# A change to a kernel

A Trainium2 kernel in Tile for eight cores. Each change is traced through the code before it is run; then its result is given, and at the end why.

## The inputs

From the reference program:

~~~python
kernel_name = 'mk_adaln_d2_jaxref_r8_e6a54d'
~~~

The reference program's inputs, by name, type and shape, before any split over the cores:

~~~text
L0_attn_x: bfloat16 [8, 512, 128]
L0_attn_W_qkv: bfloat16 [128, 384]
L0_attn_b_qkv: bfloat16 [384]
L0_attn_W_out: bfloat16 [128, 128]
L0_attn_b_out: bfloat16 [128]
L0_ffn_gate_w: bfloat16 [8, 128]
L0_ffn_rms_w: bfloat16 [128]
L0_ffn_W1: bfloat16 [8, 352, 128]
L0_ffn_W2: bfloat16 [8, 352, 128]
L0_ffn_W3: bfloat16 [8, 128, 352]
L0_c: bfloat16 [8, 128]
L0_wmod: bfloat16 [128, 768]
L1_attn_Wq: bfloat16 [128, 128]
L1_attn_bq: bfloat16 [128]
L1_attn_Wk: bfloat16 [128, 128]
L1_attn_bk: bfloat16 [128]
L1_attn_Wv: bfloat16 [128, 1024]
L1_attn_bv: bfloat16 [1024]
L1_attn_gamma: bfloat16 [128]
L1_attn_beta: bfloat16 [128]
L1_ffn_w_gate: bfloat16 [352, 128]
L1_ffn_w_up: bfloat16 [352, 128]
L1_ffn_w_down: bfloat16 [128, 352]
L1_c: bfloat16 [8, 128]
L1_wmod: bfloat16 [128, 768]
~~~

## The kernel

This version passes the check below. Parts that the changes do not touch are left out, as marked.

~~~python
import contextlib
import math
import ml_dtypes
import numpy as np
import concourse.bass as bass
from concourse import mybir
BF = mybir.dt.bfloat16
FH = mybir.dt.float16
F32 = mybir.dt.float32
U16 = mybir.dt.uint16
I32 = mybir.dt.int32
ALU = mybir.AluOpType
# ... lines 13 to 24 left out
class Sched:
    LAT = {"D": {"D": 0.13, "T": 0.16, "A": 0.18, "P": 0.16}, "T": {"T": 0.05, "D": 0.22, "A": 0.22, "P": 0.25},
           "A": {"A": 0.1, "D": 0.2, "T": 0.2, "P": 0.2}, "P": {"P": 0.11, "D": 0.12, "T": 0.15, "A": 0.15}}
# ... lines 28 to 34 left out
    def add(self, gen, prio=0.0, t=0.0, bias=0.0):
        self.chains.append({"g": gen, "prio": prio, "end": t, "base": t, "eng": None, "op": None, "n": len(self.chains), "bias": bias})
    def _advance(self, c):
        while True:
# ... lines 39 to 54 left out
            elif op[0] == "rel":
# ... lines 56 to 59 left out
    def run(self):
        while self.chains:
            best, progress = None, False
            for c in list(self.chains):
# ... lines 64 to 89 left out
                key = (min(start + c["prio"] * dur, ready + 4.0) - c["bias"], c["n"])
# ... lines 91 to 95 left out
            _, c, start, ready = best
# ... lines 97 to 112 left out
def D(n, x=1, ptr=0):
    return ("D", n / (960.0 * x) + 0.066 + 0.06 * ptr)
def T(n, m=0):
    return ("T", n / 1200.0 + 0.02 + 0.11 * m)
def A(n):
    return ("A", n * 0.000833 + 0.055)
def P(n, ns=2.3):
    return ("P", n * ns / 1000.0 + 0.09)
# ... lines 121 to 156 left out
class K:
    def __init__(self, tc, ins, outs):
        self.tc, self.nc, self.ins, self.outs = tc, tc.nc, ins, outs
    def load(self):
        nc, ins, cp = self.nc, self.ins, self.cp
        v, gp, sc, sy = nc.vector, nc.gpsimd, nc.scalar, nc.sync
        ident_np, rows_np, sel_np = _constants()
        T = lambda shape, dt, name: cp.tile(shape, dt, name=name)
# ... lines 165 to 178 left out
        sc.activation(warm[:], warm[:], ACT.Tanh)
        self.wgu = T([128, 2, 3, 128], BF, "wgu")
        self.wdn = T([128, 384], BF, "wdn")
        gp.memset(self.wgu[:, :, 2, :], 0.0)
        gp.memset(self.wdn[:, 352:384], 0.0)
        self.mhalf = T([128, 4], F32, "mhalf")
        gp.memset(self.mhalf[:], -0.5)
# ... lines 186 to 197 left out
        for _ in range(9):
# ... lines 199 to 201 left out
        sc.dma_start(out=self.c[:, 0:1], in_=ins["L0_c"][:, :].flatten().rearrange("(p f) -> p f", f=1))
        sc.dma_start(out=self.wmod[:, 0, :], in_=ins["L0_wmod"][:, :])
# ... lines 204 to 221 left out
        for a, nm in enumerate(("L1_ffn_w_gate", "L1_ffn_w_up")):
            sy.dma_start(out=self.wgu[:, a, 0:2, :], in_=ins[nm][0:256, :].rearrange("(j p) d -> p j d", p=128))
            sy.dma_start(out=self.wgu[0:96, a, 2, :], in_=ins[nm][256:352, :])
        sy.dma_start(out=self.wdn[:, 0:352], in_=ins["L1_ffn_w_down"][:, :])
# ... lines 226 to 238 left out
        for nm, t in (("L0_ffn_W1", self.w1T), ("L0_ffn_W2", self.w2T)):
            src = ins[nm][:, :, :].rearrange("e n d -> (e n) d")
            sy.dma_start_transpose(out=t[:].rearrange("p (o j) d -> p o (j d)", o=1), in_=src)
# ... lines 242 to 252 left out
    def silu_c(self, l):
        v, sc = self.nc.vector, self.nc.scalar
        th = self.wp.tile([128, 1], F32, name="th_c")
        c = self.c[:, l:l + 1]
        yield A(50)
        sc.activation(th[:], c, ACT.Tanh, scale=0.5)
        s2 = self.wp.tile([128, 1], F32, name="s2_c")
        yield D(1)
        v.scalar_tensor_tensor(s2[:], th[:], 1.0, c, op0=ALU.add, op1=ALU.mult)
        yield D(1)
        v.tensor_scalar(self.scb[:, l:l + 1], s2[:], 0.5, None, op0=ALU.mult)
    def modulation(self):
        nc, cp = self.nc, self.cp
        yield "wait", "c0"
        yield from self.silu_c(0)
# ... lines 268 to 280 left out
        yield "rel", "M"
        yield "set", "mod"
    def modulation_bc(self, l, c0, n, plan):
        nc, cp = self.nc, self.cp
        v, sc = nc.vector, nc.scalar
# ... lines 286 to 288 left out
        nc.tensor.matmul(ps[:, 0:128 * n], lhsT=self.scb[:, l:l + 1].to_broadcast([128, 128]), rhs=self.wmod[:, l, 128 * c0:128 * (c0 + n)], start=True, stop=True)
        raws = []
        for j, (kind, name) in enumerate(plan):
            src = ps[:, 128 * j:128 * j + 128]
            t = cp.tile([128, 128], F32, name=name)
            setattr(self, name, t)
            if l:
                yield par(D(128)) if j else D(128)
                if kind == "plain":
                    v.tensor_copy(t[:], src)
                elif kind == "plus1":
                    v.tensor_scalar(t[:], src, 1.0, None, op0=ALU.add)
            else:
                yield par(A(128)) if j else A(128)
                if kind == "plain":
                    sc.copy(t[:], src)
                elif kind == "plus1":
                    sc.activation(t[:], src, ACT.Identity, bias=1.0)
            if kind == "gate":
                raw = self.wp.tile([128, 128], F32, name="gate_r")
                if l:
                    v.tensor_scalar(raw[:], src, 2.0, None, op0=ALU.mult)
                else:
                    sc.activation(raw[:], src, ACT.Identity, scale=2.0)
                raws.append((raw, t))
        yield "rel", "M"
# ... lines 315 to 323 left out
    def modulation_bc0(self):
        yield "wait", "scb0", "wmod0", "wout"
        yield from self.modulation_bc(0, 2, 4, [("gate", "ga0"), ("plain", "sb0"), ("plus1", "cb0"), ("gate", "gb0")])
        gp, cp = self.nc.gpsimd, self.cp
        self.woutg = cp.tile([128, 128], FH, name="woutg")
        yield P(128)
        gp.tensor_tensor(self.woutg[:], self.wout[:], self.ga0[:], op=ALU.mult)
        self.bor = cp.tile([128, 4, 128], FH, name="bor")
        yield P(128)
        gp.tensor_tensor(self.bor[:, 0, :], self.bout[:], self.ga0[:], op=ALU.mult)
        yield P(384, 1.2)
        gp.tensor_copy(self.bor[:, 1:4, :], self.bor[:, 0:1, :].to_broadcast([128, 3, 128]))
        yield "set", "bc0"
    def modulation_bc1(self):
        yield "wait", "c1"
        yield from self.silu_c(1)
        yield from self.modulation_bc(1, 0, 4, [("plain", "sa1"), ("plus1", "ca1"), ("gate", "ga1"), ("plain", "sb1")])
        yield from self.modulation_bc(1, 4, 2, [("plus1", "cb1"), ("gate", "gb1")])
        yield "set", "bc1"
    def rstd(self, dst, var, eps, scale=None):
        gp = self.nc.gpsimd
        n = var.shape[-1]
        yield P(20)
        gp.tensor_scalar(dst, var, 1.0 if scale is None else scale, eps, op0=ALU.mult, op1=ALU.add)
        yield ("P", 0.35 + 0.16 * n)
        gp.tensor_tensor(dst, dst, self.mhalf[:, 0:n], op=ALU.pow)
    def stats(self, src, nt, name):
# ... lines 351 to 353 left out
        for t in range(nt):
            yield par(D(128)) if t else D(128)
            v.bn_stats(st[:, t, :], src[:, t, :])
# ... lines 357 to 361 left out
    def normalize(self, dst, src, mv, rs, nt):
        for t in range(nt):
            yield par(D(128, 2, 1)) if t else D(128, 2, 1)
            self.nc.vector.tensor_scalar(dst[:, t, :], src[:, t, :], mv[:, t, 0:1], rs[:, t:t + 1], op0=ALU.subtract, op1=ALU.mult)
    def mod_ln(self, out, src, nt, scale, shift, name, eps=1e-5):
        v = self.nc.vector
        mv, rs = yield from self.stats(src, nt, name)
        yield from self.rstd(rs[:], mv[:, :, 1], eps)
        tmp = self.wp.tile([128, nt, 128], F32, name="mln" + name)
        for t in range(nt):
            yield par(D(128, 1, 1))
            v.scalar_tensor_tensor(tmp[:, t, :], src[:, t, :], mv[:, t, 0:1], scale[:], op0=ALU.subtract, op1=ALU.mult)
        for t in range(nt):
            yield par(D(128, 1, 1)) if t else D(128, 1, 1)
            v.scalar_tensor_tensor(out[:, t, :], tmp[:, t, :], rs[:, t:t + 1], shift[:], op0=ALU.mult, op1=ALU.add)
    def tposes(self, src, nt, in_o=False):
        ps = self.psO.tile([128, 1024], FH, name="psO") if in_o else self.psM.tile([128, 1024], FH, name="psM")
        for t in range(nt):
            self.nc.tensor.transpose(ps[:, 128 * t:128 * t + 128], src[:, t, :], self.identf[:])
# ... lines 381 to 401 left out
    def l0_tri(self):
        gp = self.nc.gpsimd
        yield P(512, 0.5)
        gp.memset(self.tri[:], 1.0)
        yield ("P", 0.58)
# ... lines 407 to 409 left out
        cp = self.cp
# ... lines 411 to 419 left out
    def l0_ln(self, hf):
# ... lines 421 to 424 left out
        mv, rs = yield from self.stats(xs, 2, "a")
        yield from self.rstd(rs[:], mv[:, :, 1], 1e-5)
        n = self.wp.tile([128, 2, 128], FH, name="n0")
        yield from self.normalize(n, xs, mv, rs, 2)
        yield "wait", "identf"
        slot = "O" if hf else "M"
# ... lines 431 to 436 left out
        yield "rel", slot
        yield "set", "hT%d" % hf
    def l0_qk(self, hf, g):
# ... lines 440 to 448 left out
        if hf == 0 and g == 0:
            yield A(256)
# ... lines 451 to 457 left out
        yield "rel", "M"
        yield "set", "qk%d%d" % (hf, g)
    def l0_v(self, hf):
# ... lines 461 to 468 left out
        yield "rel", "M"
        yield "set", "v0%d" % hf
    def l0_S(self, hf, pr, rnd):
        nc = self.nc
        sc, gp, te = nc.scalar, nc.gpsimd, nc.tensor
        q0 = 256 * hf
        g, i0 = pr // 2, 2 * (pr % 2)
# ... lines 476 to 480 left out
        yield "acq", "S"
        yield "acq", "P%d" % n
        yield T(n, 1)
        S = self.psS.tile([128, 2, 512], F32, name="psS")
        for j in range(2):
            p0 = 32 * (i0 + j)
            for b in range(2):
# ... lines 488 to 491 left out
                if diag:
                    te.matmul(S[:, j, col:col + 128], lhsT=qk[p0:p0 + 24, 1, 128 * kt:128 * kt + 128], rhs=qk[p0:p0 + 24, 0, qs:qs + 128], start=True, stop=True)
                    col, qs, qn = col + 128, qs + 128, qn - 128
                if qn:
                    te.matmul(S[:, j, col:col + qn], lhsT=qk[p0:p0 + 16, 1, 128 * kt:128 * kt + 128], rhs=qk[p0:p0 + 16, 0, qs:qs + qn], start=True, stop=True)
# ... lines 497 to 500 left out
        yield A(2 * n + (112 if hf == 0 and g == 0 else 0))
        P_ = self.pp.tile([128, 2, n], BF, name="P0" if diag else "P1", bufs=5 if diag else 8)
        sc.activation(P_[:], S[:, :, 0:n], ACT.Exp, scale=isc)
        self.P0[hf, pr, rnd] = P_
        yield "rel", "S"
        if pr == 7 and hf == 1:
            yield "set", "exp%d" % rnd
        if diag:
            db = P_[:].rearrange("p h (b q) -> p h b q", q=128)[:, :, 0:3:2, :]
            if hf:
# ... lines 511 to 513 left out
                yield "set", "P%d%d%d" % (hf, pr, rnd)
                return
            yield ("P", 0.58)
            gp.affine_select(out=db, in_=db, pattern=[[0, 2], [0, 2], [1, 128]], compare_op=ALU.is_ge, fill=0.0, base=0, channel_multiplier=-1)
        yield "set", "P%d%d%d" % (hf, pr, rnd)
    def l0_PV(self, hf):
# ... lines 520 to 522 left out
        yield "acq", "O"
        po = self.po0[hf] = self.psO.tile([128, 2, 16, 9], F32, name="psO")
        for pr in range(8):
            ptiles = {}
            for rnd in range(hf + 1):
                yield "wait", "P%d%d%d" % (hf, pr, rnd)
                ptiles[rnd] = self.P0[hf, pr, rnd]
            yield T(200 if hf else 60, 1)
            for j in range(2):
                h = 2 * pr + j
                for t in range(2):
# ... lines 534 to 541 left out
                    for n, (P_, off, kt) in enumerate(blocks):
                        self.nc.tensor.matmul(po[:, t, h, :], lhsT=P_[:, j, off:off + 128], rhs=self.v0[:, kt, h, :], start=n == 0, stop=n == len(blocks) - 1)
            for rnd in range(hf + 1):
                yield "rel", "P%d" % (384 if rnd == hf else 512)
        v, te = self.nc.vector, self.nc.tensor
# ... lines 547 to 549 left out
        att = self.wp.tile([128, 2, 16, 8], FH, name="att0")
        yield D(256)
        v.tensor_tensor(att[:], po[:, :, :, 0:8], self.rinv0[:, ts, :].unsqueeze(3).to_broadcast([128, 2, 16, 8]), op=ALU.mult)
        yield "rel", "O"
# ... lines 554 to 556 left out
        ps = self.tposes(att[:].rearrange("p t h j -> p t (h j)"), 2)
# ... lines 558 to 560 left out
        yield "rel", "M"
# ... lines 562 to 569 left out
        yield "rel", "M"
        yield "set", "x1%d" % hf
    def guard(self, l, hf, hT, w, hd):
        nc = self.nc
        v, sc, te = nc.vector, nc.scalar, nc.tensor
        yield "acq", "O"
        yield T(1024)
        pt = self.psO.tile([128, 2, 256], F32, name="psO")
# ... lines 578 to 581 left out
        yield A(512)
        sc.activation(sq[:], pt[:].rearrange("p t n -> p (t n)"), ACT.Square)
# ... lines 584 to 593 left out
        te.matmul(cnt, lhsT=self.ones[:], rhs=self.ind[l][:, hf:hf + 1], start=True, stop=True)
# ... lines 595 to 604 left out
        yield "rel", "O"
# ... lines 606 to 609 left out
    def guard_l0(self, hf):
        yield "wait", "hT%d" % hf, "bqk0"
        yield from self.guard(0, hf, self.hT, self.wqkv[:, 0:256], 8)
    def guard_l1(self, hf):
        yield "wait", "xnT%d" % hf, "l1w"
        yield from self.guard(1, hf, self.xnT, self.wqk1[:].rearrange("p a n -> p (a n)"), 16)
    def branch(self, l):
# ... lines 617 to 624 left out
        yield "rel", "M"
        yield "set", "br%d" % l
    def head_masks(self):
        hm = self.xp.tile([128, 4], F32, name="ex_hm")
# ... lines 629 to 632 left out
    def exact_qk(self, w, rhs, sel):
        te = self.nc.tensor
        qk = self.xp.tile([128, 2, 512], FH, name="ex_qk")
        for a in range(2):
            te.matmul(self.exps[:], lhsT=w(a), rhs=rhs, start=True, stop=False)
            te.matmul(self.exps[:], lhsT=sel(a), rhs=self.rows[:], start=False, stop=True)
            self.nc.vector.tensor_copy(qk[:, a, :], self.exps[:])
        return qk
    def exact_probs(self, q, hm, k, mask, hd):
        nc = self.nc
        isc = 1.0 / math.sqrt(hd)
        qz = self.xp.tile([128, 128], FH, name="ex_q")
        nc.vector.tensor_scalar(qz[:], q, hm, None, op0=ALU.mult)
        nc.tensor.matmul(self.exps[:], lhsT=qz[:], rhs=k, start=True, stop=True)
        ss = self.xp.tile([128, 512], F32, name="ex_s")
        if mask is None:
            nc.vector.tensor_copy(ss[:], self.exps[:])
        else:
            nc.vector.tensor_tensor(ss[:], self.exps[:], mask, op=ALU.add)
        m = self.xp.tile([128, 1], F32, name="ex_m")
        nc.vector.tensor_reduce(m[:], ss[:], axis=AX.X, op=ALU.max)
        nc.vector.tensor_scalar(m[:], m[:], -isc, None, op0=ALU.mult)
        p = self.xp.tile([128, 512], BF, name="ex_p")
        nc.scalar.activation(p[:], ss[:], ACT.Exp, bias=m[:, 0:1], scale=isc)
        pt = self.exps[:, 0:256].bitcast(BF)
        for n in range(4):
            nc.tensor.transpose(pt[:, 128 * n:128 * n + 128], p[:, 128 * n:128 * n + 128], self.ident[:])
        PT = self.xp.tile([128, 4, 128], BF, name="ex_pt")
        nc.vector.tensor_copy(PT[:], pt.rearrange("p (n q) -> p n q", q=128))
        return PT
# ... lines 663 to 669 stand in the diff
        nc.gpsimd.affine_select(out=mask, in_=mask, pattern=[[128, 4], [-1, 512]], compare_op=ALU.is_ge, fill=-1e30, base=0, channel_multiplier=1)
        hm = self.head_masks()
        with self.tc.For_i(0, 4, 1) as g:
            qk = self.exact_qk(lambda a: self.wqk0[:, a, bass.ds(g, 1)].rearrange("p o i j -> p (o i j)"), self.hT[:], lambda a: self.sel[:, a, bass.ds(g, 1)].rearrange("p o i j -> p (o i j)"))
            with self.tc.For_i(0, 4, 1) as t:
                for i in range(4):
                    h = g * 4 + i
                    PT = self.exact_probs(qk[:, 0, bass.ds(t * 128, 128)], hm[:, i:i + 1], qk[:, 1, :], mask[:, bass.ds(t, 1), :].rearrange("p o k -> p (o k)"), 8)
                    po = self.exps[:, 256:265]
                    for kt in range(4):
                        te.matmul(po, lhsT=PT[:, kt, :], rhs=self.v0[:, kt, bass.ds(h, 1), :].rearrange("p o j -> p (o j)"), start=kt == 0, stop=kt == 3)
                    ri = self.xp.tile([128, 1], F32, name="ex_ri")
                    v.reciprocal(ri[:], po[:, 8:9])
                    v.tensor_scalar(att[:, bass.ds(t, 1), bass.ds(h, 1), :].rearrange("p o n j -> p (o n j)"), po[:, 0:8], ri[:, 0:1], None, op0=ALU.mult)
        for t in range(4):
            pa = self.exps[:, 256:320].bitcast(FH)
            te.transpose(pa, att[:, t].rearrange("p h j -> p (h j)"), self.identf[:])
            aT = self.xp.tile([128, 128], FH, name="ex_aT")
            v.tensor_scalar(aT[:], pa, self.bv0, None, op0=ALU.add)
            px = self.exps[:, 0:128]
            te.matmul(px, lhsT=aT[:], rhs=self.woutg[:], start=True, stop=False)
            te.matmul(px, lhsT=self.identf[:], rhs=self.bor[:, t, :], start=False, stop=True)
            v.tensor_copy(self.bor[:, t, :], px)
        v.memset(self.woutg[:], 0.0)
    def exact1(self):
        nc = self.nc
        v, te = nc.vector, nc.tensor
        big = self.xp.tile([128, 1024], F32, name="ex_big")
        oh = big[:, 0:544].rearrange("p (h q k) -> p h q k", h=8, q=4)
# ... lines 699 to 705 stand in the diff
                    h = g * 4 + i
                    PT = self.exact_probs(qp[:, bass.ds(qc * 128, 128)], hm[:, i:i + 1], qk[:, 1, :], None, 16)
                    po = self.exps[:, 256:273]
                    for kt in range(4):
                        te.matmul(po, lhsT=PT[:, kt, :], rhs=self.v1[:, kt, bass.ds(h, 1), :].rearrange("p o k -> p (o k)"), start=kt == 0, stop=kt == 3)
                    v.tensor_copy(oh[:, bass.ds(h, 1), bass.ds(qc, 1), :].rearrange("p o n k -> p (o n k)"), po)
        o = self.xp.tile([128, 4, 8, 17], F32, name="ex_o")
        for j in range(2):
            for c in range(2):
                for pr in range(4):
                    nc.sync.dma_start(out=o[64 * j:64 * j + 64, pr].rearrange("p (q c) k -> p c q k", c=2)[:, c], in_=oh[64 * c:64 * c + 64, 2 * pr + j])
        ri = self.xp.tile([128, 4, 8], F32, name="ex_ri1")
        v.reciprocal(ri[:], o[:, :, :, 16])
        ss = self.xp.tile([128, 512], F32, name="ex_s")
        tmp = ss[:].rearrange("p (n d) -> p n d", d=128)
        for pr in range(4):
            t = tmp[:, pr].rearrange("p (c k) -> p c k", k=16)
            v.tensor_tensor(t, o[:, pr, :, 0:16], ri[:, pr].unsqueeze(2).to_broadcast([128, 8, 16]), op=ALU.mult)
            v.tensor_tensor(tmp[:, pr], tmp[:, pr], self.ga1[:], op=ALU.mult)
        v.tensor_tensor(self.x2[:], tmp, self.x2[:], op=ALU.add)
        v.memset(self.ga1[:], 0.0)
    def moe_alloc(self):
        cp = self.cp
        self.gwT = cp.tile([128, 8], BF, name="gwT")
        self.w2x = {}
        for e in range(1, 8):
            rt, c = divmod(352 * e, 128)
            if c:
                t = cp.tile([128, 2, 128], BF, name="w2x%d" % e)
                self.nc.gpsimd.memset(t[:], 0.0)
# ... lines 736 to 740 left out
    def moe_gw(self):
# ... lines 742 to 748 left out
        yield "rel", "M"
        yield "set", "gwT"
    def moe_weights(self):
        yield "wait", "w2T"
        gp = self.nc.gpsimd
        for e in range(1, 8):
            rt, c = divmod(352 * e, 128)
            if c:
                t = self.w2x[rt][1]
                yield P(64, 1.5)
                gp.tensor_copy(t[:, 0, 0:c], self.w2T[:, rt, 0:c])
                yield P(64, 1.5)
                gp.tensor_copy(t[:, 1, c:128], self.w2T[:, rt, c:128])
        yield "set", "w2x"
    def moe_pre(self, hf):
        nc = self.nc
        v, gp, te = nc.vector, nc.gpsimd, nc.tensor
# ... lines 766 to 770 left out
        yield from self.mod_ln(h2, self.x1[:, ts, :], 2, self.cb0, self.sb0, "b")
# ... lines 772 to 777 left out
        yield from self.rstd(rr[:], ssq[:], 1e-6, scale=1.0 / 128)
# ... lines 779 to 787 left out
        yield "rel", "M"
# ... lines 789 to 799 left out
        yield "rel", "M"
# ... lines 801 to 807 left out
        yield ("P", 0.67)
# ... lines 809 to 831 left out
    def moe_xg(self, hf):
# ... lines 833 to 836 left out
        yield P(256)
        gp.tensor_tensor(tmp[:], self.h2[hf][:], self.gb0[:].unsqueeze(1).to_broadcast([128, 2, 128]), op=ALU.mult)
        yield P(256)
        gp.tensor_tensor(self.xg[:, ts, :], tmp[:], self.x1[:, ts, :], op=ALU.add)
        yield "set", "xg%d" % hf
    def moe_yTe(self, hf, ep):
        v, te = self.nc.vector, self.nc.tensor
# ... lines 844 to 849 left out
        for j in range(2):
            for t in range(2):
                te.matmul(pw[:, j, 128 * t:128 * t + 128], lhsT=wf[:, t, 2 * ep + j:2 * ep + j + 1].to_broadcast([128, 128]), rhs=self.identf[:], start=True, stop=True)
        yield D(512)
        v.tensor_tensor(self.yTe[:, 2 * ep:2 * ep + 2, cs], pw[:], self.yT[:, cs].unsqueeze(1).to_broadcast([128, 2, 256]), op=ALU.mult)
        yield "rel", "M"
        yield "set", "yTe%d%d" % (hf, ep)
    def moe_slots(self):
        yield "wait", "exp0", "exp1"
        yield "acq", "S"
        yield "acq", "S"
        self.moeS = [self.psS.tile([128, 2, 512], F32, name="psS") for _ in range(2)]
        self.freeU, self.freeG = [0, 1], [0, 1]
        yield "set", "moeS"
        for hf in range(2):
            for gi in range(11):
                yield "wait", "hm%d%d" % (hf, gi)
        yield "rel", "S"
        yield "rel", "S"
    def moe_up(self, hf, gi):
        v, sc, te = self.nc.vector, self.nc.scalar, self.nc.tensor
# ... lines 871 to 883 left out
        yield A(512)
        s = self.pp.tile([128, 512], BF, name="silu", bufs=3)
        sc.activation(s[:], U, ACT.Silu)
        self.freeU.append(u)
        yield "rel", "U"
# ... lines 889 to 902 left out
        if gi % 3 == 1:
            yield "acq", "GM"
            yield A(512)
            g = self.pp.tile([128, 512], BF, name="gmoe", bufs=2)
            sc.copy(g[:], G)
            self.freeG.append(gs)
            yield "rel", "G"
            yield P(512, 2.3)
            self.nc.gpsimd.tensor_tensor(h[:], s[:], g[:], op=ALU.mult)
            yield "rel", "GM"
        else:
            yield D(512)
            v.tensor_tensor(h[:], s[:], G, op=ALU.mult)
            self.freeG.append(gs)
            yield "rel", "G"
        yield "rel", "SL"
        self.hm[hf, gi] = h
        yield "set", "hm%d%d" % (hf, gi)
    def moe_down(self, hf):
        v = self.nc.vector
        ts = slice(2 * hf, 2 * hf + 2)
        yield "wait", "hm%d0" % hf, "w3T"
        yield "acq", "O"
        po = self.psO.tile([128, 2, 128], F32, name="psO")
        for gi in range(11):
            yield "wait", "hm%d%d" % (hf, gi)
            yield T(290)
            h = self.hm[hf, gi]
            for r in range(2):
                rt = 2 * gi + r
                for t in range(2):
                    self.nc.tensor.matmul(po[:, t, :], lhsT=h[:, 256 * r + 128 * t:256 * r + 128 * t + 128], rhs=self.w3T[:, rt, :], start=rt == 0 and t == 0, stop=rt == 21, skip_group_check=True)
            yield "rel", "H"
        tmp = self.wp.tile([128, 2, 128], F32, name="x2t")
        yield D(256)
        v.tensor_tensor(tmp[:], po[:], self.gb0[:].unsqueeze(1).to_broadcast([128, 2, 128]), op=ALU.mult)
        yield "rel", "O"
        yield "wait", "xg%d" % hf
        yield D(256)
# ... lines 942 to 967 stand in the diff
        g.tensor_tensor(xn[:], e[:], xn[:], op=ALU.add)
        yield P(n, 2)
        g.tensor_tensor(e[:], xn[:], e[:], op=ALU.subtract)
# ... lines 971 to 978 stand in the diff
        b = lambda ap: ap.rearrange("p (b k) -> p b k", k=16)
        am = wp.tile([128, nb], F32, name=name + "am")
        yield D(n)
        v.tensor_reduce(am[:], b(src), axis=AX.X, op=ALU.max, apply_absolute_value=True)
        s = wp.tile([128, nb], F32, name=name + "s")
        yield D(nb)
        v.tensor_scalar(s[:], am[:], NUDGE / 6.0, eps, op0=ALU.mult, op1=ALU.max)
# ... lines 986 to 1002 stand in the diff
        g.tensor_tensor(b(out), b(r[:]), s[:].unsqueeze(2).to_broadcast([128, nb, 16]), op=ALU.mult)
    def l1_alloc(self):
        cp, gp = self.cp, self.nc.gpsimd
        self.xnT = cp.tile([128, 512], FH, name="xnT")
        self.qT1 = [cp.tile([128, 512], FH, name="qT1_%d" % g) for g in range(2)]
        self.kT1 = [cp.tile([128, 512], FH, name="kT1_%d" % g) for g in range(2)]
# ... lines 1009 to 1014 stand in the diff
        yield P(128, 3)
        gp.memset(self.v1[:], 1.0)
        for t in range(4):
            yield P(1)
            gp.memset(self.hq[t][:, 352:384], 0.0)
        yield "set", "l1mem"
    def l1_weights(self):
        cp, op = self.cp, self.op
        v, gp = self.nc.vector, self.nc.gpsimd
        yield "wait", "wl1", "identf", "l1mem"
        for a in range(2):
            yield P(128, 1.2)
            gp.tensor_copy(self.wqkp[:, a].rearrange("p g i j -> p (g i) j")[:, :, 0:16], self.wqk1[:, a, :].rearrange("p (h j) -> p h j", j=16))
        self.wvs = cp.tile([128, 128], FH, name="wvs")
        w8 = self.wv1[:].rearrange("p (g k) -> p g k", k=8)
        t4 = op.tile([128, 128, 4], F32, name="wvs4")
        for h in range(4):
            hs = slice(32 * h, 32 * h + 32)
            yield P(128, 2)
            gp.tensor_tensor(t4[:, hs], w8[:, hs, 0:4], w8[:, hs, 4:8], op=ALU.add)
        t2 = op.tile([128, 128, 2], F32, name="wvs2")
        yield P(256)
        gp.tensor_tensor(t2[:], t4[:, :, 0:2], t4[:, :, 2:4], op=ALU.add)
        yield P(128)
        gp.tensor_tensor(self.wvs[:], t2[:, :, 0], t2[:, :, 1], op=ALU.add)
        bvs = op.tile([128, 1], F32, name="bvs")
        yield D(8)
        v.tensor_reduce(bvs[:], self.bv1[:], axis=AX.X, op=ALU.add)
        self.bvr = cp.tile([128, 128], FH, name="bvr")
        yield D(128, 4, 1)
        v.tensor_scalar(self.bvr[:], self.identf[:], bvs[:, 0:1], None, op0=ALU.mult)
        yield "set", "l1w"
    def fp4_weights(self):
        sy, gp, cp = self.nc.sync, self.nc.gpsimd, self.cp
        yield "wait", "qw0", "qw1", "qw2", "bc1"
        yield P(128, 1)
        self.wguT = cp.tile([128, 2, 384], FH, name="wguT")
        sy.dma_start_transpose(out=self.wguT[:].rearrange("p a (j n) -> p (a j) n", n=128), in_=self.wguq[:].rearrange("p j d -> p (j d)"))
        wt = self.op.tile([128, 3, 128], FH, name="wdqT")
        sy.dma_start_transpose(out=wt[:], in_=self.wdq[:])
# ... lines 1055 to 1057 left out
        yield ("A", 0.0)
        yield ("set", "wT_issued")
        yield ("wait", "wT")
        yield P(384, 2)
        gp.tensor_tensor(self.wdT[:], wt[:], hgb[:].unsqueeze(1).to_broadcast([128, 3, 128]), op=ALU.mult)
        yield "set", "wdT"
    def l1_pre(self, hf):
        nc = self.nc
        v, sc, te = nc.vector, nc.scalar, nc.tensor
# ... lines 1067 to 1071 left out
        yield from self.mod_ln(h3, self.x2[:, ts, :], 2, self.ca1, self.sa1, "b")
        mv, rs = yield from self.stats(h3, 2, "c")
        yield from self.rstd(rs[:], mv[:, :, 1], 1e-5)
        nn = self.wp.tile(B3, FH, name="n3")
        yield from self.normalize(nn, h3, mv, rs, 2)
# ... lines 1077 to 1082 left out
        yield "rel", "M"
        yield "set", "xnT%d" % hf
    def l1_qk(self, hf, g):
        v, sc, te = self.nc.vector, self.nc.scalar, self.nc.tensor
# ... lines 1087 to 1095 left out
        qp, kp = pq[:, 0, :].rearrange("p (r c) -> p r c", c=8), pq[:, 1, :]
        rest = slice(0, 128)
        if hf == 1 and g == 0:
            rest = slice(64, 128)
            yield D(256)
            v.tensor_copy(qs[0:64], qp[0:64])
            yield par(A(256))
            sc.copy(ks[0:64], kp[0:64])
            yield "set", "lqk1p"
        yield "wait", "ok1%d" % hf
        ok = self.ok[1][rest, hf:hf + 1]
        yield D(256, 1, 1)
        v.tensor_scalar(qs[rest], qp[rest], ok, None, op0=ALU.mult)
        yield par(A(370))
        sc.activation(ks[rest], kp[rest], ACT.Copy, scale=ok)
        yield "rel", "M"
        yield "set", "lqk%d%d" % (hf, g)
    def l1_v(self, hf):
        te = self.nc.tensor
        yield "wait", "xnT%d" % hf, "l1w"
        slot = "O" if hf else "M"
        yield "acq", slot
        yield T(512)
        pv = (self.psO if hf else self.psM).tile([128, 2, 128], F32, name="ps" + slot)
        for t in range(2):
            te.matmul(pv[:, t, :], lhsT=self.xnT[:, 256 * hf + 128 * t:256 * hf + 128 * t + 128], rhs=self.wvs[:], start=True, stop=False)
            te.matmul(pv[:, t, :], lhsT=self.ones[:], rhs=self.bvr[:], start=False, stop=True)
        yield D(256)
        self.nc.vector.tensor_copy(self.v1[:, 2 * hf:2 * hf + 2, :, 0:16], pv[:].rearrange("p t (h j) -> p t h j", j=16))
        yield "rel", slot
        yield "set", "lv%d" % hf
    def l1_S(self, pr, kp, qh):
        g, i0 = pr // 2, 2 * (pr % 2)
        gated = pr == 0 and (kp or qh)
        if kp + qh < 2:
            yield "wait", "lqk0%d" % g
        if kp + qh:
# ... lines 1133 to 1139 stand in the diff
            for b in range(2):
                k0 = 256 * kp + 128 * b
                self.nc.tensor.matmul(S[:, j, b, :], lhsT=self.kT1[g][p0:p0 + 32, k0:k0 + 128], rhs=self.qT1[g][p0:p0 + 32, 256 * qh:256 * qh + 256], start=True, stop=True)
        P_ = self.pp.tile([128, 2, 512], BF, name="P1", bufs=8)
        isc = 0.25
        if gated:
            yield "wait", "sc1"
            isc = self.sc1[:, 0:1]
        yield A(1024 + 112 * bool(gated))
        self.nc.scalar.activation(P_[:].rearrange("p j (b q) -> p j b q", b=2), S[:], ACT.Exp, scale=isc)
# ... lines 1150 to 1155 stand in the diff
        yield "acq", "O"
        po = self.psO.tile([128, 8, 17], F32, name="psO")
# ... lines 1158 to 1164 stand in the diff
                        for c in range(8):
                            q0 = 256 * b + 32 * c
                            te.matmul(o[:, c, :], lhsT=self.P1[pr, kp, qh][:, j, q0:q0 + 32], rhs=self.v1[:, 2 * kp + b, 2 * pr + j, :], start=kp + b + c == 0, stop=kp + b == 2, skip_group_check=True)
                yield "rel", "P512"
        yield "wait", "br1"
        ri = self.wp.tile([128, 8], F32, name="ri1")
        yield D(30)
        v.reciprocal(ri[:], po[:, :, 16])
        rg = self.wp.tile([128, 8, 16], F32, name="rg1")
        yield D(128)
        v.tensor_tensor(rg[:], self.ga1[:].rearrange("p (c k) -> p c k", k=16), ri[:].unsqueeze(2).to_broadcast([128, 8, 16]), op=ALU.mult)
        tmp = self.wp.tile([128, 8, 16], F32, name="x3t")
        yield D(128)
        v.tensor_tensor(tmp[:], po[:, :, 0:16], rg[:], op=ALU.mult)
        yield "rel", "O"
        yield D(128)
        v.tensor_tensor(self.x3[:, pr, :], tmp[:].rearrange("p c k -> p (c k)"), self.x2[:, pr, :], op=ALU.add)
        yield "set", "x3%d" % pr
# ... lines 1183 to 1192 stand in the diff
        xqT = self.wp.tile([128, 128], FH, name="xqT")
# ... lines 1194 to 1217 stand in the diff
        for j in range(3):
            te.transpose(ps[:, 128 * j:128 * j + 128], self.hq[t][:, 128 * j:128 * j + 128], self.identf[:])
        hqT = self.wp.tile([128, 3, 128], FH, name="hqT")
        yield A(384)
        sc.copy(hqT[:], ps[:, 0:384].rearrange("p (j d) -> p j d", d=128))
        yield "rel", "M"
        yield "acq", "M"
        yield T(384)
        pd = self.psM.tile([128, 128], F32, name="psM")
        for j in range(3):
            te.matmul(pd[:], lhsT=hqT[:, j, :], rhs=self.wdT[:, j, :], start=j == 0, stop=j == 2)
        yield D(128)
        v.tensor_tensor(self.yo[t][:], pd[:], self.x3[:, t, :], op=ALU.add)
        yield "rel", "M"
        yield "wait", "cc"
        yield ("P", 0.1)
        cc, every = self.cc, self.every
        inc = cc.remote_dma_broadcast_einops(every[t][:], self.yo[t][:], remote_sem=cc.sems[t], repeat="R p f -> S p R f")
        cc.wait_inc(cc.sems[t], inc, acquire=[every[t][:]])
        nc.sync.dma_start(out=self.outs[0][:, 128 * t:128 * t + 128, :].rearrange("r p d -> p r d"), in_=every[t][:])
    def open_collective(self, stack):
        yield "wait", "wdT"
        yield ("P", 0.05)
        self.cc = stack.enter_context(self.tc.collective(replica_groups=[list(range(8))], shared_outs=[e[:] for e in self.every], sems=4))
        yield "set", "cc"
    def run(self):
        tc, cp_ = self.tc, None
        with (
# ... lines 1246 to 1251 stand in the diff
            tc.psum_pool(name="psO", bufs=2) as self.psO,
            tc.psum_pool(name="psM", bufs=2) as self.psM,
            contextlib.ExitStack() as stack,
        ):
            self.P0, self.po0, self.hm, self.P1, self.wf, self.h2 = ({} for _ in range(6))
            self.yo = [self.cp.tile([128, 128], BF, name="yo%d" % t) for t in range(4)]
            self.every = [self.cp.tile([128, 8, 128], BF, name="every%d" % t) for t in range(4)]
            self.wguq = self.op.tile([128, 6, 128], FH, name="wguq")
            self.wdq = self.op.tile([128, 384], FH, name="wdq")
            stack.enter_context(tc.manual_schedule(engines={E.PE, E.Activation, E.DVE, E.Pool, E.SP}))
            self.l0_alloc()
            self.load()
            self.schedule(stack)
    def schedule(self, stack):
        s = Sched({"M": 2, "O": 2, "S": 2, "P384": 5, "H": 4, "SL": 3, "GM": 2, "U": 2, "G": 2, "P512": 8})
        s.free.update(D=2.2, P=2.2, T=4.0, A=2.0)
        for t, names in ((2.6, "x"), (2.9, "ident"), (2.8, "c0"), (3.3, "wqkv"), (4.0, "wmod0"), (5.8, "sel"), (6.2, "bqk0"), (7.0, "c1"), (8.0, "wout"), (14.0, "colb"), (14.5, "gw"), (9.5, "wg0"), (10.0, "wg1"), (10.5, "wd"), (17.5, "w1T"), (20, "w2T"), (23, "w3T"), (26, "wl1")):
            s.at(t, names)
        s.add(self.l0_ln(0))
        s.add(self.modulation())
        s.add(self.l0_weights())
        for hf in range(2):
            if hf == 0:
                s.add(self.guard_l0(0))
                s.add(self.l0_ln(1), 0.05)
                s.add(self.guard_l0(1), 0.05)
            for pr in range(8):
                if pr % 2 == 0:
                    s.add(self.l0_qk(hf, pr // 2), 0.2)
                if pr == 0:
                    s.add(self.l0_v(hf), 0.2)
                for rnd in range(hf, -1, -1):
                    s.add(self.l0_S(hf, pr, rnd))
            if hf == 0:
                s.add(self.modulation_bc0(), 0.0, 5.0)
            else:
                s.add(self.branch(0))
            s.add(self.l0_PV(hf))
            s.add(self.moe_pre(hf), bias=0.0)
            for ep in range(4):
                s.add(self.moe_yTe(hf, ep))
        s.add(self.moe_slots())
        for hf in range(2):
            for gi in range(11):
                s.add(self.moe_up(hf, gi))
            s.add(self.moe_down(hf))
            s.add(self.moe_xg(hf), 1.0)
            s.add(self.l1_pre(hf), bias=0.0)
            s.add(self.guard_l1(hf))
            for g in range(2):
                s.add(self.l1_qk(hf, g))
            s.add(self.l1_v(hf))
        s.add(self.l0_tri(), 1.0, 8.0)
        s.add(self.l0_cols(), 1.0)
        s.add(self.moe_gw(), 1.0)
        s.add(self.l1_alloc(), 3, 10.0)
# ... lines 1308 to 1326 stand in the diff
        s.at(s.events["wT_issued"][0] + 4.5, "wT")
def kernel(tc, ins, outs):
    K(tc, ins, outs).run()
~~~

## The check

Each version is built for the chip and then run in the instruction-level simulator with its race detector on. The run must end, and the outputs must be finite and agree with the reference within bounds. A version can fail by a data race, a semaphore race, a deadlock, NaN or inf, wrong values, a read of memory that it has not written, or a refusal by the build. The simulator fills memory that was never written with NaN and refuses most reads of bytes that still belong to an earlier tile. Tile gives a tile its slot at its first write; tiles of one tag take their slots in the order in which the code first writes them, while other ready work may be reordered; a deadlock over slots is found when the kernel is built.

## Change 1, to the kernel above

~~~diff
--- before.py
+++ after.py
@@ -663,7 +663,7 @@
     def exact0(self):
         nc = self.nc
         v, te = nc.vector, nc.tensor
-        att = self.xp.tile([128, 4, 16, 8], FH, name="ex_att")
+        att = self.xp.tile([128, 512], FH, name="ex_att")[:].rearrange("p (t h j) -> p t h j", t=4, j=8)
         big = self.xp.tile([128, 1024], F32, name="ex_big")
         mask = big[:].bitcast(BF).rearrange("p (t k) -> p t k", k=512)
         nc.gpsimd.memset(mask, 0.0)
@@ -699,7 +699,7 @@
         hm = self.head_masks()
         with self.tc.For_i(0, 2, 1) as g:
             qk = self.exact_qk(lambda a: self.wqkp[:, a, bass.ds(g, 1)].rearrange("p o i j -> p (o i j)"), self.xnT[:], lambda a: self.sel1[:, a, bass.ds(g * 4, 4), :].rearrange("p i j -> p (i j)"))
-            qp = self.xp.tile([128, 512], FH, name="ex_qp")
+            qp = self.xp.tile([128, 512], FH, name="ex_att")
             v.tensor_copy(qp[:].rearrange("p (c r) -> p r c", r=64), qk[:, 0, :].rearrange("p (r c) -> p r c", c=8))
             with self.tc.For_i(0, 4, 1) as qc:
                 for i in range(4):
@@ -942,26 +942,32 @@
         v.tensor_tensor(self.x2[:, ts, :], tmp[:], self.xg[:, ts, :], op=ALU.add)
         yield "set", "x2%d" % hf
     def hi16(self, t):
-        return t[:].bitcast(U16).rearrange("p (n two) -> p n two", two=2)[:, :, 1]
+        return t.bitcast(U16).rearrange("p (n two) -> p n two", two=2)[:, :, 1]
+    def quants(self):
+        for a in range(2):
+            yield "wait", "wg%d" % a
+            yield from self.quant(self.wgu[:, a].rearrange("p j d -> p (j d)"), 128, 24, self.wguq[:, 3 * a:3 * a + 3, :].rearrange("p j d -> p (j d)"), "qw%d" % a)
+        yield "wait", "wd"
+        yield from self.quant(self.wdn[:], 128, 24, self.wdq[:], "qw2")
     def quant(self, src, P_, nb, out, name):
         v, g, op = self.nc.vector, self.nc.gpsimd, self.op
         n = nb * 16
         b = lambda ap: ap.rearrange("p (b k) -> p b k", k=16)
-        am = op.tile([P_, nb], F32, name=name + "am")
+        am = op.tile([P_, nb], F32, name="qwam")
         yield D(n)
         v.tensor_reduce(am[:], b(src), axis=AX.X, op=ALU.max, apply_absolute_value=True)
-        s = op.tile([P_, nb], F32, name=name + "s")
+        s = op.tile([P_, nb], F32, name="qws")
         yield D(nb)
         v.tensor_scalar(s[:], am[:], NUDGE / 6.0, 1e-12, op0=ALU.mult, op1=ALU.max)
-        ri = op.tile([P_, nb], F32, name=name + "ri")
+        ri = op.tile([P_, nb], F32, name="qwri")
         yield D(nb, 0.16)
         v.reciprocal(ri[:], s[:])
-        xn = op.tile([P_, n], F32, name=name + "xn")
+        xn = op.tile([P_, n], F32, name="qwxn")
         yield P(n, 1.8)
         g.tensor_tensor(b(xn[:]), b(src), ri[:].unsqueeze(2).to_broadcast([P_, nb, 16]), op=ALU.mult)
-        e = op.tile([P_, n], BF, name=name + "e")
+        e = op.tile([P_, n], BF, name="qwe")
         yield D(n, 2)
-        v.tensor_scalar(e[:].bitcast(U16), self.hi16(xn), 0x7F80, None, op0=ALU.bitwise_and)
+        v.tensor_scalar(e[:].bitcast(U16), self.hi16(xn[:]), 0x7F80, None, op0=ALU.bitwise_and)
         yield D(n, 4)
         v.tensor_scalar(e[:], e[:], 1.0, MAGIC, op0=ALU.max, op1=ALU.mult)
         yield P(n, 2)
@@ -971,8 +977,8 @@
         yield P(n, 1.8)
         g.tensor_tensor(b(out), b(e[:]), s[:].unsqueeze(2).to_broadcast([P_, nb, 16]), op=ALU.mult)
         yield "set", name
-    def quant_act(self, src, nb, out, eps, name, last):
-        v, wp = self.nc.vector, self.wp
+    def quant_act(self, src, nb, out, eps, name, last, padd=False):
+        v, wp = self.nc.vector, self.fp
         g = v if last else self.nc.gpsimd
         n = nb * 16
         mul = (lambda: D(n)) if last else (lambda: P(n, 2.1))
@@ -986,17 +992,17 @@
         ri = wp.tile([128, nb], F32, name=name + "ri")
         yield D(nb, 0.16)
         v.reciprocal(ri[:], s[:])
-        xn = wp.tile([128, n], F32, name=name + "xn")
+        xn = src
         yield mul()
-        g.tensor_tensor(b(xn[:]), b(src), ri[:].unsqueeze(2).to_broadcast([128, nb, 16]), op=ALU.mult)
+        g.tensor_tensor(b(xn), b(src), ri[:].unsqueeze(2).to_broadcast([128, nb, 16]), op=ALU.mult)
         c = wp.tile([128, n], BF, name=name + "c")
         yield D(n, 2)
         v.tensor_scalar(c[:].bitcast(U16), self.hi16(xn), 0x7F80, None, op0=ALU.bitwise_and)
         yield D(n, 4)
         v.tensor_scalar(c[:], c[:], 1.0, 96.0, op0=ALU.max, op1=ALU.mult)
         r = wp.tile([128, n], BF, name=name + "r")
-        yield D(n)
-        v.tensor_tensor(r[:], c[:], xn[:], op=ALU.add)
+        yield P(n, 2.1) if padd else D(n)
+        (g if padd else v).tensor_tensor(r[:], c[:], xn, op=ALU.add)
         yield D(n, 2)
         v.tensor_tensor(r[:], r[:], c[:], op=ALU.subtract)
         yield mul()
@@ -1009,6 +1015,7 @@
         self.x3 = cp.tile([128, 4, 128], F32, name="x3")
         self.wqkp = cp.tile([128, 2, 2, 4, 32], BF, name="wqkp")
         self.v1 = cp.tile([128, 4, 8, 17], FH, name="v1")
+        self.warms = cp.tile([128, 1], F32, name="warms")
         self.hq = [cp.tile([128, 384], FH, name="hq%d" % t) for t in range(4)]
         yield P(128, 3)
         gp.memset(self.wqkp[:], 0.0)
@@ -1133,7 +1140,7 @@
             yield "wait", "lqk1p" if gated else "lqk1%d" % g
         yield "acq", "S"
         yield "acq", "P512"
-        yield T(512, 1)
+        yield T(430)
         S = self.psS.tile([128, 2, 2, 256], F32, name="psS")
         for j in range(2):
             p0 = 32 * (i0 + j)
@@ -1150,6 +1157,16 @@
         yield "rel", "S"
         self.P1[pr, kp, qh] = P_
         yield "set", "Q%d%d%d" % (pr, kp, qh)
+    def silu_table(self):
+        yield "wait", "Q311", "tanh0"
+        yield A(1)
+        self.nc.scalar.activation(self.warms[:], self.mhalf[:, 0:1], ACT.Silu)
+        yield "set", "silu"
+    def silu_table(self):
+        yield "wait", "Q311", "tanh0"
+        yield A(1)
+        self.nc.scalar.activation(self.warms[:], self.mhalf[:, 0:1], ACT.Silu)
+        yield "set", "silu"
     def l1_PV(self, pr):
         v, te = self.nc.vector, self.nc.tensor
         yield "wait", "lv0", "lv1", "Q%d00" % pr, "Q%d01" % pr
@@ -1158,7 +1175,7 @@
         for kp in range(2):
             for qh in range(2):
                 yield "wait", "Q%d%d%d" % (pr, kp, qh)
-                yield T(900, 1)
+                yield T(620)
                 for j in range(2):
                     o = po[64 * j + 32 * qh:64 * j + 32 * qh + 32]
                     for b in range(2):
@@ -1183,10 +1200,10 @@
     def ffn(self, t):
         v, sc, te, nc = self.nc.vector, self.nc.scalar, self.nc.tensor, self.nc
         yield "wait", "x3%d" % t, "wdT"
-        h4 = self.wp.tile([128, 1, 128], F32, name="h4")
-        yield from self.mod_ln(h4, self.x3[:, t:t + 1, :], 1, self.cb1, self.sb1, "d")
-        xq = self.wp.tile([128, 1, 128], FH, name="xq")
-        yield from self.quant_act(h4[:, 0, :], 8, xq[:, 0, :], 1e-12, "qx", t == 3)
+        h4 = self.fp.tile([128, 1, 128], F32, name="h4%d" % t)
+        yield from self.mod_ln(h4, self.x3[:, t:t + 1, :], 1, self.cb1, self.sb1, "d%d" % t)
+        xq = self.fp.tile([128, 1, 128], FH, name="xq%d" % t)
+        yield from self.quant_act(h4[:, 0, :], 8, xq[:, 0, :], 1e-12, "qx%d" % t, t == 3)
         yield "acq", "M"
         yield T(128)
         ps = self.tposes(xq, 1)
@@ -1194,24 +1211,41 @@
         yield A(128)
         sc.copy(xqT[:], ps[:, 0:128])
         yield "rel", "M"
-        yield "acq", "O"
-        yield "acq", "O"
-        yield T(704)
-        pg = self.psO.tile([128, 352], F32, name="psO")
-        te.matmul(pg[:], lhsT=xqT[:], rhs=self.wguT[:, 0, 0:352], start=True, stop=True)
-        pu = self.psO.tile([128, 352], F32, name="psO")
-        te.matmul(pu[:], lhsT=xqT[:], rhs=self.wguT[:, 1, 0:352], start=True, stop=True)
-        th = self.wp.tile([128, 352], F32, name="thf")
-        yield A(352)
-        sc.activation(th[:], pg[:], ACT.Tanh, scale=0.5)
-        h = self.wp.tile([128, 352], F32, name="hf")
-        yield D(352)
-        v.scalar_tensor_tensor(h[:], th[:], 1.0, pg[:], op0=ALU.add, op1=ALU.mult)
-        yield "rel", "O"
-        yield D(352)
-        v.tensor_tensor(h[:], h[:], pu[:], op=ALU.mult)
-        yield "rel", "O"
-        yield from self.quant_act(h[:], 22, self.hq[t][:, 0:352], 2e-12, "qh", t == 3)
+        if t == 0:
+            yield "acq", "O"
+            yield "acq", "O"
+            yield T(704)
+            pg, pu = (self.psO.tile([128, 352], F32, name="psO")[:] for _ in range(2))
+        else:
+            yield "wait", "silu"
+            yield "acq", "S"
+            yield T(704)
+            S = self.psS.tile([128, 2, 512], F32, name="psS")
+            pg, pu = S[:, 0, 0:352], S[:, 1, 0:352]
+        te.matmul(pg, lhsT=xqT[:], rhs=self.wguT[:, 0, 0:352], start=True, stop=True)
+        te.matmul(pu, lhsT=xqT[:], rhs=self.wguT[:, 1, 0:352], start=True, stop=True)
+        if t == 3:
+            yield "wait", "hq0"
+        th = self.fp.tile([128, 352], F32, name="thf%d" % (t % 3))
+        h = self.fp.tile([128, 352], F32, name="hf%d" % (t % 3))
+        if t == 0:
+            yield A(352)
+            sc.activation(th[:], pg, ACT.Tanh, scale=0.5)
+            yield "set", "tanh0"
+            yield D(352)
+            v.scalar_tensor_tensor(h[:], th[:], 1.0, pg, op0=ALU.add, op1=ALU.mult)
+            yield "rel", "O"
+            yield D(352)
+            v.tensor_tensor(h[:], h[:], pu, op=ALU.mult)
+            yield "rel", "O"
+        else:
+            yield A(352)
+            sc.activation(th[:], pg, ACT.Silu)
+            yield D(352)
+            v.scalar_tensor_tensor(h[:], th[:], 2.0, pu, op0=ALU.mult, op1=ALU.mult)
+            yield "rel", "S"
+        yield from self.quant_act(h[:], 22, self.hq[t][:, 0:352], 2e-12, "qh%d" % (t % 3), t == 3, t in (1, 2))
+        yield "set", "hq%d" % t
         yield "acq", "M"
         yield T(384)
         ps = self.psM.tile([128, 1024], FH, name="psM")
@@ -1246,6 +1280,7 @@
             tc.sbuf_pool(name="const", bufs=1) as self.cp,
             tc.sbuf_pool(name="once", bufs=1) as self.op,
             tc.sbuf_pool(name="work", bufs=2) as self.wp,
+            tc.sbuf_pool(name="ffn", bufs=1) as self.fp,
             tc.sbuf_pool(name="exact", bufs=1) as self.xp,
             tc.sbuf_pool(name="probs", bufs=4) as self.pp,
             tc.psum_pool(name="psS", bufs=2) as self.psS,
@@ -1308,19 +1343,19 @@
         s.add(self.moe_weights(), 3, 14.0)
         s.add(self.modulation_bc1(), 2, 20.0)
         s.add(self.l1_weights(), 3)
-        for a in range(2):
-            s.add(self.quant(self.wgu[:, a].rearrange("p j d -> p (j d)"), 128, 24, self.wguq[:, 3 * a:3 * a + 3, :].rearrange("p j d -> p (j d)"), "qw%d" % a), 3, 15.0)
-        s.add(self.quant(self.wdn[:], 128, 24, self.wdq[:], "qw2"), 3, 15.0)
+        s.add(self.quants(), 3, 15.0)
         s.add(self.fp4_weights(), 1.0)
         s.add(self.transposed(s), 1.0)
         s.add(self.open_collective(stack))
+        s.add(self.silu_table())
+        s.add(self.silu_table())
         for pr in range(4):
             for kp, qh in ((0, 0), (0, 1), (1, 0), (1, 1)):
                 s.add(self.l1_S(pr, kp, qh))
             if pr == 0:
                 s.add(self.branch(1))
-            s.add(self.l1_PV(pr))
-            s.add(self.ffn(pr))
+            s.add(self.l1_PV(pr), bias=0.3 * (pr == 3))
+            s.add(self.ffn(pr), bias=0.3 * (pr == 3))
         s.run()
     def transposed(self, s):
         yield "wait", "wT_issued"
~~~

### Trace

1. Hunks in order.
- exact0: `att` becomes a `[128, 512]` FH tile viewed as `p t h j`, tag `ex_att`.
- exact1: `qp` takes tag `ex_att` in place of `ex_qp`.
- `hi16` takes an AP. A new chain `quants` runs three `quant` calls in series, on shared `once` tags `qwam`, `qws`, `qwri`, `qwxn`, `qwe`.
- `quant_act`: pool `fp`, in-place `xn = src`, optional Pool add.
- `warms` is added to `l1_alloc`; two `T` cost estimates change.
- `silu_table` is defined twice; a new event is `silu`.
- ffn: tiles per `t` in `fp`; for t≥1 the up/gate product goes to a `psS` slot and uses `ACT.Silu`; events `tanh0` and `hq%d`.
- Pool `ffn` with bufs=1; schedule adds `quants`, two `silu_table` chains and biases.

2. `att`. 512 elements with t=4, j=8 give h=16, so strides are 128, 8, 1, as in the old `[128, 4, 16, 8]`. `att[:, bass.ds(t, 1), bass.ds(h, 1), :]` writes offset 128t+8h: first 0, middle (t=2, h=7) 312, last (3, 15) 504..511. All 512 are written before `te.transpose(pa, att[:, t]...)` reads them.
`qp` is `[128, 512]` FH, 1024 bytes, the same as `att`. Could exact1's `qp` overlay a live `att`? `att` is a local of exact0, whose last read is the fourth transpose; exact1 writes `qp` whole by `v.tensor_copy(qp[:]...)` before `exact_probs` reads it. In exact1 no other tile carries that tag, and the tag's release orders the two.

3. `hi16`. The printed callers are `self.hi16(xn[:])` in `quant` and `self.hi16(xn)` in `quant_act`, where `xn` is `h4[:, 0, :]` or `h[:]`, both F32 APs. The bitcast gives 256 or 704 U16, and the odd index is the high half. It fits.

4. `quants`. For a=0 it waits `wg0`, a=1 `wg1`, then `wd`; all three are posted by `s.at`. Every `quant` ends with `yield "set", name`, so `qw0`, `qw1`, `qw2` still reach `fp4_weights`.
Can the shared bufs=1 tags close a cycle? The second call's `am` is written only after the first call's final `g.tensor_tensor(b(out), b(e[:]), s[:]...)` has been emitted, because `yield from` is serial. Every reader of the old tile precedes the new first write in program order, so the slot wait points backwards. The DVE write of the new `s` crosses from a Pool read, a dependency that Tile puts a semaphore on.

5. In-place `xn`. `g.tensor_tensor(b(xn), b(src), ri...)` reads and writes each element at the same address, the plain elementwise form. Is the old `src` needed later? `am` was reduced before it, and `c`, `r` and `out` use `xn`, `c`, `r`, `s`. `h4` and `h` have no reader after `quant_act`. The lost original is not missed.

6. Pool add. For t in (1, 2), `last` is False, so `g` is GpSimd; operands `r`, `c` (BF) and `xn` (F32) are in SBUF, so the PSUM ban in the Trainium skill's PSUM page is not touched. Rounding to bf16 with 96·2^e still happens on the write of `r`. For t=0 and t=3 `padd` is False and the DVE does it.

7. Gate arithmetic. t=0: h = (tanh(pg/2)+1)·pg·pu = 2·silu(pg)·pu. t≥1: `scalar_tensor_tensor(h, th, 2.0, pu, mult, mult)` = 2·silu(pg)·pu. The factor 2 agrees, so `2e-12` and the halving applied in `wdT` remain right. The DVE takes one PSUM input, `pu`; `th` is SBUF.

8. PSUM slot. `S` is `[128, 2, 512]` F32, 4 KiB, the same bytes as the scores tile. `pg = S[:, 0, 0:352]` lies in its first bank, `pu = S[:, 1, 0:352]` in its second; each 1408 bytes, so no matmul crosses a bank. Both have start and stop. Silu reads bank one after the matmul, DVE reads bank two; `rel S` follows the DVE instruction, and both reads of the tile are in the trace by then. For t=0 the generator expression makes two `psO` tiles, each written once.

9. Scheduler resources. Could ffn(0), holding one O and wanting another, lock with a PV? A PV holding O waits for `Q` events, which need S and P512. ffn for t≥1 takes S only after `silu`, which is after `Q311`. ffn(3) may hold S while waiting `hq0`; ffn(0) needs only O and M on the way to `hq0`, and PV needs no S. So S does not close a ring. Removing the O pairs of t≥1 lessens the demand on O. The body of the scheduler's acquire is left out.

10. `fp` reuse. t=0 and t=3 share `thf0`, `hf0` and the `qh0` tags. t=3 first writes `th` after `yield "wait", "hq0"`, and `hq0` is set after the last emitted read of `qh0` tiles and `hf0`. t=1 and t=2 have their own. `h4%d`, `xq%d`, `qx%d` are distinct. No forward slot wait there.

11. `xqT` stays in `wp`, bufs=2, and now ffn(1) and ffn(2) may hold it while waiting `silu`. Can ffn(3) write a third before ffn(1)'s matmuls are emitted? ffn(3) needs `x33`, which needs PV(3), which waits `Q311`. At `Q311` the silu chain also becomes ready, if `tanh0` is set, with 1-element work. ffn(3) still has PV's matmuls, `x33`, stats, a rstd on Pool, `mod_ln`, and the eight operations of `quant_act` before `sc.copy(xqT...)`, several microseconds. If `tanh0` is late because ffn(0) lacks O, PV(3) itself releases O before `x33`, leaving ffn(0) that same span for one matmul pair and a tanh. If `wdT` is late, all four start together, with ffn(0) first by chain number. The order holds by margin, though no line enforces it.

12. `silu_table` twice. The second definition replaces an identical first; two chains each write `warms` on ScalarE. The writes are the same value, on one engine whose queue is strict FIFO, and Tile tracks the WAW. `warms` is allocated in `l1_alloc`, whose `l1mem` is waited for by `l1_weights`, upstream of `Q311`. `mhalf` is memset in `load`. `silu` is set twice; the handler for set is left out, and the second set comes when the event is already met.

13. Space. `fp` per partition: h4 2048, xq 1024, thf 4224, hf 4224, qx about 2.4 KiB, qh about 5 KiB, near 19 KiB. `wp` loses about 15 KiB (h4, xq, thf, hf, both quant sets with `xn`, times two) and gains about 3 KiB of `mlnd` tags plus small stats. `once` loses about 5 KiB and `exact` 1 KiB. Net growth is about 1 to 2 KiB; the total cannot be formed from the printed lines.

14. Weighing. No data race, unwritten read or illegal operand was found, and the values agree algebraically. The riskiest new access is the third `xqT` write in step 11, where the chain `Q311` → `silu` runs ahead of PV(3) → `x33` → quantisation; next is the `thf0`/`hf0` reuse, closed by `yield "wait", "hq0"`. The forecast is a pass, with a build-time slot deadlock as the leading alternative.

Verdict before the run: it passes the check (chance of passing: 85 in 100).

### Result

The version passed the check.

## Why change 1 passed

A near version deadlocked:

~~~text
concourse.bass_interp.DeadlockException: Deadlock detected!
Tile h40_2599 (needed by I-2612, InstTensorScalarPtr from kernel.py::376) is waiting for a slot of tag 'h40' (without tag= or offset=, a tile's tag is its name) of pool 'ffn' (bufs=1); all of that tag's slots are held by h40_2477.
If the tiles on a line above must be live at the same time, raise bufs= for their tag or give some of them another tag.
Core 0, ins I-2615, InstTensorReduce from kernel.py::988 deadlocked waiting for instruction I-2612, InstTensorScalarPtr from kernel.py::376 to complete in instruction I-2615
[cut]
~~~

From that version to this one:

~~~diff
--- before.py
+++ after.py
@@ -1201,12 +1201,12 @@
         v, sc, te, nc = self.nc.vector, self.nc.scalar, self.nc.tensor, self.nc
         yield "wait", "x3%d" % t, "wdT"
-        h4 = self.fp.tile([128, 1, 128], F32, name="h4%d" % (t % 3))
-        yield from self.mod_ln(h4, self.x3[:, t:t + 1, :], 1, self.cb1, self.sb1, "d%d" % (t % 3))
-        xq = self.fp.tile([128, 1, 128], FH, name="xq%d" % (t % 3))
-        yield from self.quant_act(h4[:, 0, :], 8, xq[:, 0, :], 1e-12, "qx%d" % (t % 3), t == 3)
+        h4 = self.fp.tile([128, 1, 128], F32, name="h4%d" % t)
+        yield from self.mod_ln(h4, self.x3[:, t:t + 1, :], 1, self.cb1, self.sb1, "d%d" % t)
+        xq = self.fp.tile([128, 1, 128], FH, name="xq%d" % t)
+        yield from self.quant_act(h4[:, 0, :], 8, xq[:, 0, :], 1e-12, "qx%d" % t, t == 3)
         yield "acq", "M"
         yield T(128)
         ps = self.tposes(xq, 1)
-        xqT = self.fp.tile([128, 128], FH, name="xqT%d" % (t % 3))
+        xqT = self.wp.tile([128, 128], FH, name="xqT")
         yield A(128)
         sc.copy(xqT[:], ps[:, 0:128])
@@ -1225,4 +1225,6 @@
         te.matmul(pg, lhsT=xqT[:], rhs=self.wguT[:, 0, 0:352], start=True, stop=True)
         te.matmul(pu, lhsT=xqT[:], rhs=self.wguT[:, 1, 0:352], start=True, stop=True)
+        if t == 3:
+            yield "wait", "hq0"
         th = self.fp.tile([128, 352], F32, name="thf%d" % (t % 3))
         h = self.fp.tile([128, 352], F32, name="hf%d" % (t % 3))
@@ -1244,4 +1246,5 @@
             yield "rel", "S"
         yield from self.quant_act(h[:], 22, self.hq[t][:, 0:352], 2e-12, "qh%d" % (t % 3), t == 3, t in (1, 2))
+        yield "set", "hq%d" % t
         yield "acq", "M"
         yield T(384)
@@ -1249,5 +1252,5 @@
         for j in range(3):
             te.transpose(ps[:, 128 * j:128 * j + 128], self.hq[t][:, 128 * j:128 * j + 128], self.identf[:])
-        hqT = self.fp.tile([128, 3, 128], FH, name="hqT%d" % (t % 3))
+        hqT = self.wp.tile([128, 3, 128], FH, name="hqT")
         yield A(384)
         sc.copy(hqT[:], ps[:, 0:384].rearrange("p (j d) -> p j d", d=128))
~~~

The near version broke on tile reuse between ffn(0) and ffn(3). Pool `ffn` has bufs=1, so two tiles with the same name share one slot, and the later first write waits until the earlier tile's accesses are done.

The near version names the tile `"h4%d" % (t % 3)`, so t=0 and t=3 both use tag `h40`. Its message says that I-2612, needing h40_2599, waits for a slot held by h40_2477, and that I-2615, a reduce, waits for I-2612. By the printed line numbers, line 376 is the second `scalar_tensor_tensor` of `mod_ln`, which here writes ffn(3)'s `h4`, and line 988 is the reduce of `quant_act`. Likely ffn(0)'s remaining users of `h40` come later in an engine's fixed order, so the slot never frees; the cut message does not print them.

The passing version gives `h4`, `xq`, the `mod_ln` name and `qx` the suffix `t`, so those tags never meet. `thf`, `hf` and `qh` keep `t % 3`, but `yield "wait", "hq0"` stands before ffn(3) writes them. `yield "set", "hq%d" % t` follows ffn(0)'s `quant_act`, so every reader of those old tiles is already in the program. `xqT` returns to the two slots of `wp`.

The deciding rule comes from the message and the stated slot rule: when all of a tag's slots are held, one must be freed by work that does not itself have to wait for the next first write.

On a chip. No chip run of this version is shown, and a pass in the simulator leaves that open.

The trace in hindsight. Step 10 decided it: distinct `h4%d`, `xq%d`, `qx%d`, and `hq0` ahead of the shared `thf0`, `hf0` and `qh0`. The near version's message bears it out for `h40`.

Step 11 is false in "the eight operations of `quant_act`": there are nine (reduce, scale, reciprocal, multiply, mask, scale of `c`, add, subtract, final multiply). It is also false in "with ffn(0) first by chain number": the scheduler's `key` subtracts `c["bias"]` and uses the chain number only to break a tie, and this change gives ffn(3) a bias of 0.3 and ffn(0) none. Its conclusion that the `xqT` slots free in time held in this run.

Step 11 closed the `xqT` reuse by a guessed time margin. The pass settles it for this schedule only. Step 12 on the second `set`, step 9 on the acquire and step 13 on the space total rested on left-out lines; the pass settles that these caused no failure here.

To carry over. When chains that the scheduler may interleave get tiles from a bufs=1 pool with names taken modulo a count, check for each shared tag that an event set after the old tile's last reader is waited for before the new tile's first write, or that the names differ.
